# A change to a kernel

A Trainium2 kernel in Tile. Each change is traced through the code before it is run; then its result is given, and at the end why.

## The inputs

From the reference program:

~~~python
kernel_name = 'mk_conv_preact_d2_conv_nchw32_4fd965'
def setup_inputs(seed: int = 0):
    np.random.seed(seed)
    _w = jnp.asarray
    def _rec_inputs():
        import jax
        import jax.numpy as jnp
        _gk = jax.random.key(seed)
        x = -0.00033 + 1 * jax.random.normal(jax.random.fold_in(_gk, 1), (8, 32, 252, 252), jnp.float32)
        return x
    x = _rec_inputs()
    def _L0_conv_setup():
        import jax, jax.numpy as jnp
        import numpy as np
        key = jax.random.key(seed)
        k1, k2 = jax.random.split(key)
        x = jax.random.normal(k1, (8, 32, 252, 252), dtype=jnp.float32)
        weight = jax.random.normal(k2, (32, 32, 5, 5), dtype=jnp.float32)
        return {'x': x, 'weight': weight}
    _L0_conv_all = _L0_conv_setup()
    _L0_conv_in = {k: v for k, v in _L0_conv_all.items() if k in ('weight', )}
    del _L0_conv_all
    def _L1_conv_setup():
        import jax, jax.numpy as jnp
        import numpy as np
        key = jax.random.key(seed)
        k1, k2 = jax.random.split(key)
        x = jax.random.normal(k1, (8, 32, 252, 252), dtype=jnp.float32)
        weight = jax.random.normal(k2, (32, 32, 5, 5), dtype=jnp.float32)
        return {'x': x, 'weight': weight}
    _L1_conv_all = _L1_conv_setup()
    _L1_conv_in = {k: v for k, v in _L1_conv_all.items() if k in ('weight', )}
    del _L1_conv_all
    return {
        "x": x,
        "L0_conv_weight": _L0_conv_in["weight"],
        "L1_conv_weight": _L1_conv_in["weight"],
    }
~~~

## The kernel

This version passes the check below. Lines that stand in the diff are not repeated here, as marked.

~~~python
from contextlib import ExitStack
import concourse.bass as bass
import concourse.tile as tile
from concourse import mybir
from concourse.masks import make_identity
from concourse._compat import with_exitstack
F32 = mybir.dt.float32
BF16 = mybir.dt.bfloat16
# ... lines 9 to 17 stand in the diff
    B, C, H, W = x.shape
    K = w0.shape[1]
    assert (C, K, H, W) == (32, 5, 252, 252)
    NB = H // 2
# ... lines 22 to 28 stand in the diff
    NPIX = NB * NB
    PIECE = 1134
# ... lines 31 to 37 stand in the diff
    vpool = ctx.enter_context(tc.tile_pool(name="vpool", bufs=1))
    cpool = ctx.enter_context(tc.tile_pool(name="cpool", bufs=2))
    wpool = ctx.enter_context(tc.tile_pool(name="wpool", bufs=3))
    opool = ctx.enter_context(tc.tile_pool(name="opool", bufs=2))
# ... lines 42 to 205 stand in the diff
        v.tensor_add(u[:, 1], u[:, 3], g1)
# ... lines 207 to 378 stand in the diff
    import concourse.bacc as _bacc
    import concourse.tile as _tile
    from concourse import mybir as _mybir
    from concourse.bass_utils import run_bass_kernel_spmd as _run
    laid = {
        "x": _np.ascontiguousarray(inputs["x"]),
        "L0_conv_weight": _np.ascontiguousarray(_np.transpose(inputs["L0_conv_weight"], (1, 2, 3, 0))),
        "L1_conv_weight": _np.ascontiguousarray(_np.transpose(inputs["L1_conv_weight"], (1, 2, 3, 0))),
    }
    nc = _bacc.Bacc("TRN2", target_bir_lowering=False, num_devices=1)
    arrays, args = {}, []
    for name, a in laid.items():
        arrays[f"in_{name}_dram"] = a
        args.append(nc.dram_tensor(f"in_{name}_dram", a.shape, _mybir.dt.from_np(a.dtype), kind="ExternalInput").ap())
    for i, (shape, dtype) in enumerate(_OUTS):
        dt = _mybir.dt.from_np(_np.dtype(dtype))
        args.append(nc.dram_tensor(f"out_{i}_dram", shape, dt, kind="ExternalOutput").ap())
    with _tile.TileContext(nc) as tc:
        tile_conv_preact_x2(tc, *args)
    r = _run(nc, [arrays], core_ids=[0])
    got = tuple(r.results[0][f"out_{i}_dram"] for i in range(len(_OUTS)))
    return got[0]
~~~

## The check

Each version is built for the chip and then run in the instruction-level simulator with its race detector on. The run must end, and the outputs must be finite and agree with the reference within bounds. A version can fail by a data race, a semaphore race, a deadlock, NaN or inf, wrong values, a read of memory that it has not written, or a refusal by the build. The simulator fills memory that was never written with NaN and refuses most reads of bytes that still belong to an earlier tile. Tile gives a tile its slot at its first write; tiles of one tag take their slots in the order in which the code first writes them, while other ready work may be reordered; a deadlock over slots is found when the kernel is built.

## Change 1, to the kernel above

~~~diff
--- before.py
+++ after.py
@@ -9,9 +9,11 @@
 AF = mybir.ActivationFunctionType
 ALU = mybir.AluOpType
 AX = mybir.AxisListType
+E = mybir.EngineType
 P = 128
 Q = 32
 EPS = 1e-5
+SLOT = 15.3
 @with_exitstack
 def tile_conv_preact_x2(ctx: ExitStack, tc: tile.TileContext, x: bass.AP, w0: bass.AP, w1: bass.AP, out: bass.AP):
     nc = tc.nc
@@ -22,7 +24,6 @@
     NT = 4
     ROWS = 4 * NT
     NCH = 8
-    HALF = 10
     WIN = (NB + 2, NB + 3)
     WOUT = (NB, NB + 1)
     WMAX = WIN[1]
@@ -31,7 +32,7 @@
     NPIECE = NPIX // PIECE
     NU = 6 * 3 * P
     const = ctx.enter_context(tc.tile_pool(name="const", bufs=1))
-    xpool = ctx.enter_context(tc.tile_pool(name="xpool", bufs=3))
+    xpool = ctx.enter_context(tc.tile_pool(name="xpool", bufs=2))
     spool = ctx.enter_context(tc.tile_pool(name="spool", bufs=2))
     ypool = ctx.enter_context(tc.tile_pool(name="ypool", bufs=9))
     tpool = ctx.enter_context(tc.tile_pool(name="tpool", bufs=5))
@@ -42,164 +43,204 @@
     small = ctx.enter_context(tc.tile_pool(name="small", bufs=2))
     dram = ctx.enter_context(tc.tile_pool(name="dram", bufs=1, space=bass.MemoryType.DRAM))
     psum = ctx.enter_context(tc.tile_pool(name="psum", bufs=4, space=bass.MemoryType.PSUM))
+    V, A, G, T, S = nc.vector, nc.scalar, nc.gpsimd, nc.tensor, nc.sync
+    stt = V.scalar_tensor_tensor
+    table = []
+    def at(t: float, fn, *args, **kw):
+        table.append((t, len(table), fn, args, kw))
     def ps_tile(name: str):
         return psum.tile([P, 2, 512], F32, tag="ps", name=name)
     def quad(cp: int, rp: int) -> slice:
         q = 2 * cp + rp
         return slice(q * Q, (q + 1) * Q)
+    quads = [(cp, rp) for cp in range(2) for rp in range(2)]
     halves = [slice(0, 64), slice(64, 128)]
-    copy = nc.scalar.copy
     def runs(rows):
         got = []
-        for at, r in enumerate(rows):
+        for i, r in enumerate(rows):
             if got and r == got[-1][1] + 2 * got[-1][2]:
                 got[-1][2] += 1
             else:
-                got.append([at, r, 1])
+                got.append([i, r, 1])
         return got
     def image_row(r: int) -> int:
         if r < 0:
             return -r if r == -1 else 0
         return {252: 250, 253: 249, 254: 2, 255: 3, 256: 3}.get(r, r)
-    xs = {}
+    xs, xtail = {}, {}
     def load(b: int, c: int, h: int):
-        t = xpool.tile([P, HALF, 256], F32, tag="xs", name=f"xs_{b}_{c}_{h}")
-        q0 = c * ROWS + h * 8
-        for cp in range(2):
-            for rp in range(2):
-                rows = [image_row(2 * (q0 + i) - 3 + rp) for i in range(HALF)]
-                for at, r, n in runs(rows):
-                    nc.sync.dma_start(
-                        t[quad(cp, rp), at : at + n, 1 - cp : 1 - cp + W], x[b, :, r : r + 2 * n - 1 : 2, :]
-                    )
-        copy(t[0:64, :, 0:255:254], t[0:64, :, 2:251:248])
-        copy(t[64:128, :, 252:253], t[64:128, :, 250:251])
-        copy(t[64:128, :, 254:255], t[64:128, :, 2:3])
-        xs[b, c, h] = t
-    wraw = []
-    for l, w in enumerate((w0, w1)):
-        t = ypool.tile([P, K, K, C], F32, tag="y", name=f"wraw{l}")
+        if h == 2:
+            t = xtail[b] = small.tile([P, 2, 256], F32, tag="xtail", name=f"xtail_{b}")
+            lo, n = 0, 2
+        else:
+            if h == 0:
+                xs[b, c] = xpool.tile([P, ROWS, 256], F32, tag="xs", name=f"xs_{b}_{c}")
+            t = xs[b, c]
+            lo, n = 8 * h, 8
+        q0 = c * ROWS + 8 * h
+        for cp, rp in quads:
+            rows = [image_row(2 * (q0 + i) - 3 + rp) for i in range(n)]
+            for i, r, m in runs(rows):
+                S.dma_start(
+                    t[quad(cp, rp), lo + i : lo + i + m, 1 - cp : 1 - cp + W], x[b, :, r : r + 2 * m - 1 : 2, :]
+                )
+    def borders(b: int, c: int, h: int):
+        t = xtail[b] if h == 2 else xs[b, c][:, 8 * h : 8 * h + 8]
+        G.tensor_copy(t[0:64, :, 0:255:254], t[0:64, :, 2:251:248])
+        G.tensor_copy(t[64:128, :, 252:253], t[64:128, :, 250:251])
+        G.tensor_copy(t[64:128, :, 254:255], t[64:128, :, 2:3])
+    def parts(c: int):
+        return (0, 1, 2) if c == NCH - 1 else (0, 1)
+    ident = const.tile([P, P], F32, tag="ident", name="ident")
+    member = const.tile([P, C // 2], F32, tag="member", name="member")
+    member2 = const.tile([P, C // 2], F32, tag="member2", name="member2")
+    avg = {}
+    coef = const.tile([P, 5], F32, tag="coef", name="coef")
+    eye = const.tile([P, Q], F32, tag="eye", name="eye")
+    resid = const.tile([P, 6, Q], F32, tag="resid", name="resid")
+    def matrices():
+        avg_yy = const.tile([P, 4, C // 2, 2], F32, tag="avg_yy", name="avg_yy")
+        avg_sy = const.tile([P, 4, C // 2, 2], F32, tag="avg_sy", name="avg_sy")
+        avg_ss = const.tile([P, C // 2, 8], F32, tag="avg_ss", name="avg_ss")
+        V.tensor_reduce(member, ident.rearrange("p (g j) -> p g j", j=8), axis=AX.X, op=ALU.add)
         for q in range(4):
-            nc.scalar.dma_start(t[q * Q : (q + 1) * Q], w)
-        wraw.append(t)
-    ident = const.tile([P, P], F32, tag="ident", name="ident")
-    make_identity(nc, ident)
-    member = const.tile([P, C // 2], F32, tag="member", name="member")
-    avg_yy = const.tile([P, 4, C // 2, 2], F32, tag="avg_yy", name="avg_yy")
-    avg_sy = const.tile([P, 4, C // 2, 2], F32, tag="avg_sy", name="avg_sy")
-    avg_ss = const.tile([P, C // 2, 8], F32, tag="avg_ss", name="avg_ss")
-    nc.vector.tensor_reduce(member, ident.rearrange("p (g j) -> p g j", j=8), axis=AX.X, op=ALU.add)
-    for q in range(4):
-        for e in range(2):
-            nc.vector.tensor_scalar(avg_sy[:, q, :, e], member, 1.0 / 8, None, ALU.mult)
-    for j in range(8):
-        nc.vector.tensor_scalar(avg_ss[:, :, j], member, 1.0 / 8, None, ALU.mult)
-    member2 = const.tile([P, C // 2], F32, tag="member2", name="member2")
-    nc.vector.tensor_reduce(
-        member2, ident.rearrange("p (q g e) -> p g q e", q=4, e=2), axis=AX.XY, op=ALU.add
-    )
-    for q in range(4):
-        for e in range(2):
-            nc.vector.tensor_scalar(avg_yy[:, q, :, e], member2, 1.0 / 8, None, ALU.mult)
-    avg_yy = avg_yy.rearrange("p q g e -> p (q g e)")
-    avg_sy = avg_sy.rearrange("p q g e -> p (q g e)")
-    avg_ss = avg_ss.rearrange("p g j -> p (g j)")
-    coef = const.tile([P, 5], F32, tag="coef", name="coef")
-    for i, v in enumerate((1.0, -3.0, 3.0, 6.0, -1.0)):
-        nc.vector.memset(coef[:, i : i + 1], v)
-    def stats_tile(b: int, l: int):
+            for e in range(2):
+                V.tensor_scalar(avg_sy[:, q, :, e], member, 1.0 / 8, None, ALU.mult)
+        for j in range(8):
+            V.tensor_scalar(avg_ss[:, :, j], member, 1.0 / 8, None, ALU.mult)
+        V.tensor_reduce(member2, ident.rearrange("p (q g e) -> p g q e", q=4, e=2), axis=AX.XY, op=ALU.add)
+        for q in range(4):
+            for e in range(2):
+                V.tensor_scalar(avg_yy[:, q, :, e], member2, 1.0 / 8, None, ALU.mult)
+        avg["yy"] = avg_yy.rearrange("p q g e -> p (q g e)")
+        avg["sy"] = avg_sy.rearrange("p q g e -> p (q g e)")
+        avg["ss"] = avg_ss.rearrange("p g j -> p (g j)")
+        for i, v in enumerate((1.0, -3.0, 3.0, 6.0, -1.0)):
+            V.memset(coef[:, i : i + 1], v)
+    GR = ((0.25, -1 / 6, -1 / 6, 1 / 24, 1 / 24, 0.0), (0.0, -1 / 6, 1 / 6, 1 / 12, -1 / 12, 0.0))
+    def residual(eng):
+        V.tensor_reduce(eye, ident.rearrange("p (q o) -> p o q", o=Q), axis=AX.X, op=ALU.add)
+        for cp, rp in quads:
+            for k in range(6):
+                eng.tensor_scalar(resid[quad(cp, rp), k, :], eye[quad(cp, rp), :], GR[1 - rp][k], None, ALU.mult)
+    stats, norm = {}, {}
+    def begin_sums(b: int, l: int):
         n = (NPIECE, NCH)[l]
-        return (
+        stats[b, l] = (
             small.tile([P, 2, n], F32, tag=f"acc{l}", name=f"acc_{b}_{l}"),
             small.tile([P, 1], F32, tag=f"negk{l}", name=f"negk_{b}_{l}"),
         )
-    stats, norm = {}, {}
-    def sums(b: int, l: int, i: int, n: int, src, same, junk):
+    def first_sum(b: int, l: int, i: int, n: int, src, junk, reduce: bool = False):
         if i == 0:
-            stats[b, l] = stats_tile(b, l)
+            begin_sums(b, l)
         acc, negk = stats[b, l]
-        nc.scalar.activation(same, src, AF.Identity, accum_out=acc[:, 0, i : i + 1])
+        if reduce:
+            V.tensor_reduce(acc[:, 0, i : i + 1], src, axis=AX.X, op=ALU.add)
+        else:
+            A.activation(junk, src, AF.Identity, accum_out=acc[:, 0, i : i + 1])
         if i == 0:
-            nc.vector.tensor_scalar(negk, acc[:, 0, 0:1], -1.0 / n, None, ALU.mult)
-        nc.scalar.activation(junk, src, AF.Square, bias=negk, accum_out=acc[:, 1, i : i + 1])
-    def input_stats(b: int, i: int):
+            V.tensor_scalar(negk, acc[:, 0, 0:1], -1.0 / n, None, ALU.mult)
+    def second_sum(b: int, l: int, i: int, src, junk):
+        acc, negk = stats[b, l]
+        A.activation(junk, src, AF.Square, bias=negk, accum_out=acc[:, 1, i : i + 1])
+    pieces = {}
+    def load_piece(b: int, i: int):
         src = x[b].rearrange("ch h w -> (ch h w)").rearrange("(p n) -> p n", p=P)
-        t = spool.tile([P, PIECE], F32, tag="st", name=f"st_{b}_{i}")
-        nc.sync.dma_start(t, src[:, i * PIECE : (i + 1) * PIECE])
-        sums(b, 0, i, PIECE, t, t, t)
-    def finish_stats(b: int, l: int):
+        if b == 0:
+            t = ypool.tile([P, PIECE], F32, tag="y", name=f"st_{b}_{i}")
+        else:
+            t = spool.tile([P, PIECE], F32, tag="st", name=f"st_{b}_{i}")
+        S.dma_start(t, src[:, i * PIECE : (i + 1) * PIECE])
+        pieces[b, i] = t
+    def piece_sums(b: int, i: int, reduce: bool = False):
+        t = pieces.pop((b, i))
+        first_sum(b, 0, i, PIECE, t, t, reduce)
+        second_sum(b, 0, i, t, t)
+    def tiny(name: str, b: int, l: int, n: int = 1):
+        return small.tile([P, n], F32, tag=name, name=f"{name}_{b}_{l}")
+    chain = {}
+    def moments(b: int, l: int):
         acc, negk = stats.pop((b, l))
-        own, other = ((avg_ss, avg_sy), (avg_yy, None))[l]
-        def s(name: str, n: int = 1):
-            return small.tile([P, n], F32, tag=name, name=f"{name}_{b}_{l}")
-        tot = s("tot", 2)
-        nc.vector.tensor_reduce(tot, acc, axis=AX.X, op=ALU.add)
-        mv = s("mv", 2)
-        nc.vector.tensor_scalar(mv, tot, 1.0 / NPIX, None, ALU.mult)
-        dk = s("dk")
-        nc.vector.tensor_add(dk, mv[:, 0:1], negk)
-        nvar = s("nvar")
-        nc.vector.scalar_tensor_tensor(nvar, dk, dk, mv[:, 1:2], ALU.mult, ALU.subtract)
+        tot = tiny("tot", b, l, 2)
+        V.tensor_reduce(tot, acc, axis=AX.X, op=ALU.add)
+        mv = tiny("mv", b, l, 2)
+        V.tensor_scalar(mv, tot, 1.0 / NPIX, None, ALU.mult)
+        dk = tiny("dk", b, l)
+        V.tensor_add(dk, mv[:, 0:1], negk)
+        nvar = tiny("nvar", b, l)
+        stt(nvar, dk, dk, mv[:, 1:2], ALU.mult, ALU.subtract)
+        chain[b, l] = [mv, nvar]
+    def group_mean(b: int, l: int):
+        mv = chain[b, l][0]
         pm = ps_tile(f"pm_{b}_{l}")
-        nc.tensor.matmul(pm[:, 0, 0:1], own, mv[:, 0:1], start=True, stop=True)
-        if other is not None:
-            nc.tensor.matmul(pm[:, 1, 0:1], other, mv[:, 0:1], start=True, stop=True)
-        mean = s("mean", 2)
-        n = 1 if other is None else 2
-        nc.vector.tensor_copy(mean[:, 0:n], pm[:, 0:n, 0])
-        dev = s("dev")
-        nc.vector.tensor_sub(dev, mv[:, 0:1], mean[:, 0:1])
-        sq = s("sq")
-        nc.vector.scalar_tensor_tensor(sq, dev, dev, nvar, ALU.mult, ALU.subtract)
+        T.matmul(pm[:, 0, 0:1], avg[("ss", "yy")[l]], mv[:, 0:1], start=True, stop=True)
+        if l == 0:
+            T.matmul(pm[:, 1, 0:1], avg["sy"], mv[:, 0:1], start=True, stop=True)
+        chain[b, l].append(pm)
+    def deviations(b: int, l: int):
+        mv, nvar, pm = chain[b, l]
+        n = 2 - l
+        mean = tiny("mean", b, l, 2)
+        V.tensor_copy(mean[:, 0:n], pm[:, 0:n, 0])
+        m = tiny(f"means{l}", b, l, 5)
+        V.tensor_scalar(m, coef, mean[:, n - 1 : n], None, ALU.mult)
+        dev = tiny("dev", b, l)
+        V.tensor_sub(dev, mv[:, 0:1], mean[:, 0:1])
+        sq = tiny("sq", b, l)
+        stt(sq, dev, dev, nvar, ALU.mult, ALU.subtract)
+        norm[b, l] = [None, m]
+        chain[b, l] = [sq]
+    def group_var(b: int, l: int):
         pv = ps_tile(f"pv_{b}_{l}")
-        nc.tensor.matmul(pv[:, 0, 0:1], own if other is None else other, sq, start=True, stop=True)
-        var = s("var")
-        nc.vector.tensor_scalar(var, pv[:, 0, 0:1], EPS, None, ALU.add)
-        std = s("std")
-        nc.scalar.activation(std, var, AF.Sqrt)
-        inv = s("inv")
-        nc.vector.reciprocal(inv, std)
-        fix = s("fix")
-        nc.vector.tensor_mul(fix, inv, inv)
-        nc.vector.tensor_mul(fix, fix, var)
-        nc.vector.tensor_scalar(fix, fix, -0.5, 1.5, ALU.mult, ALU.add)
-        rstd = s(f"rstd{l}")
-        nc.vector.tensor_mul(rstd, inv, fix)
-        m = s(f"means{l}", 5)
-        nc.vector.tensor_scalar(m, coef, mean[:, n - 1 : n], None, ALU.mult)
-        norm[b, l] = (rstd, m)
-    eye = const.tile([P, Q], F32, tag="eye", name="eye")
-    nc.vector.tensor_reduce(eye, ident.rearrange("p (q o) -> p o q", o=Q), axis=AX.X, op=ALU.add)
-    G = ((0.25, -1 / 6, -1 / 6, 1 / 24, 1 / 24, 0.0), (0.0, -1 / 6, 1 / 6, 1 / 12, -1 / 12, 0.0))
-    resid = const.tile([P, 6, Q], F32, tag="resid", name="resid")
-    for cp in range(2):
-        for rp in range(2):
-            for k in range(6):
-                nc.vector.tensor_scalar(
-                    resid[quad(cp, rp), k, :], eye[quad(cp, rp), :], G[1 - rp][k], None, ALU.mult
-                )
-    udram = []
-    scaled = {}
-    def transform_weights(l: int):
+        T.matmul(pv[:, 0, 0:1], avg[("sy", "yy")[l]], chain[b, l][0], start=True, stop=True)
+        chain[b, l] = [pv]
+    def variance(b: int, l: int):
+        var = tiny("var", b, l)
+        V.tensor_scalar(var, chain[b, l][0][:, 0, 0:1], EPS, None, ALU.add)
+        std = tiny("std", b, l)
+        A.activation(std, var, AF.Sqrt)
+        chain[b, l] = [var, std]
+    def inverse(b: int, l: int):
+        var, std = chain.pop((b, l))
+        inv = tiny("inv", b, l)
+        V.reciprocal(inv, std)
+        fix = tiny("fix", b, l)
+        V.tensor_mul(fix, inv, inv)
+        V.tensor_mul(fix, fix, var)
+        V.tensor_scalar(fix, fix, -0.5, 1.5, ALU.mult, ALU.add)
+        rstd = tiny(f"rstd{l}", b, l)
+        V.tensor_mul(rstd, inv, fix)
+        norm[b, l][0] = rstd
+    def finish_stats(t: float, b: int, l: int):
+        at(t, moments, b, l)
+        at(t + 0.95, group_mean, b, l)
+        at(t + 1.8, deviations, b, l)
+        at(t + 3.5, group_var, b, l)
+        at(t + 4.6, variance, b, l)
+        at(t + 5.8, inverse, b, l)
+    udram, uraw, wraw, scaled = {}, {}, {}, {}
+    def load_weights(l: int, eng):
+        t = ypool.tile([P, K, K, C], F32, tag="y", name=f"wraw{l}")
+        for q in range(4):
+            eng.dma_start(t[q * Q : (q + 1) * Q], (w0, w1)[l])
+        wraw[l] = t
+    def transform_weights(l: int, v):
         blocks = ypool.tile([P, 3, 3, P], F32, tag="y", name=f"blocks{l}")
-        nc.vector.memset(blocks, 0.0)
-        for cp in range(2):
-            for rp in range(2):
-                for cq in range(2):
-                    for rq in range(2):
-                        rr = [i for i in range(3) if 0 <= 2 * i - rp + rq < K]
-                        cc = [i for i in range(3) if 0 <= 2 * i - cp + cq < K]
-                        a, e = 2 * rr[0] - rp + rq, 2 * cc[0] - cp + cq
-                        n, m = len(rr), len(cc)
-                        at = (2 * cq + rq) * Q
-                        for i in range(n):
-                            nc.vector.tensor_copy(
-                                blocks[quad(cp, rp), rr[0] + i, cc[0] : cc[0] + m, at : at + Q],
-                                wraw[l][quad(cp, rp), a + 2 * i, e : e + 2 * m - 1 : 2, :],
-                            )
-        u = wpool.tile([P, 6, 3, P], F32, tag="u", name=f"u_{l}")
+        v.memset(blocks, 0.0)
+        for cp, rp in quads:
+            for cq, rq in quads:
+                rr = [i for i in range(3) if 0 <= 2 * i - rp + rq < K]
+                cc = [i for i in range(3) if 0 <= 2 * i - cp + cq < K]
+                a, e = 2 * rr[0] - rp + rq, 2 * cc[0] - cp + cq
+                n, m = len(rr), len(cc)
+                to = (2 * cq + rq) * Q
+                for i in range(n):
+                    v.tensor_copy(
+                        blocks[quad(cp, rp), rr[0] + i, cc[0] : cc[0] + m, to : to + Q],
+                        wraw[l][quad(cp, rp), a + 2 * i, e : e + 2 * m - 1 : 2, :],
+                    )
+        u = wpool.tile([P, 6, 3, P], F32, tag="u", name=f"uraw{l}")
         g2, g1, g0 = (blocks[:, i] for i in range(3))
-        v = nc.vector
         v.tensor_scalar(u[:, 0], g0, 0.25, None, ALU.mult)
         v.tensor_copy(u[:, 5], g2)
         v.tensor_add(u[:, 3], g0, g2)
@@ -207,172 +248,251 @@
         v.tensor_scalar(u[:, 1], u[:, 1], -1 / 6, None, ALU.mult)
         v.tensor_sub(u[:, 2], g1, u[:, 3])
         v.tensor_scalar(u[:, 2], u[:, 2], 1 / 6, None, ALU.mult)
-        v.scalar_tensor_tensor(g0, g2, 4.0, g0, ALU.mult, ALU.add)
-        v.scalar_tensor_tensor(u[:, 3], g1, 2.0, g0, ALU.mult, ALU.add)
+        v.tensor_scalar(g2, g2, 4.0, None, ALU.mult)
+        v.tensor_add(g0, g0, g2)
+        v.tensor_scalar(g1, g1, 2.0, None, ALU.mult)
+        v.tensor_add(u[:, 3], g0, g1)
         v.tensor_scalar(u[:, 3], u[:, 3], 1 / 24, None, ALU.mult)
-        v.scalar_tensor_tensor(u[:, 4], g1, -2.0, g0, ALU.mult, ALU.add)
+        v.tensor_sub(u[:, 4], g0, g1)
         v.tensor_scalar(u[:, 4], u[:, 4], 1 / 24, None, ALU.mult)
+        uraw[l] = u
+    def keep_weights(l: int):
         d = dram.tile([P, NU], F32, tag=f"ud{l}", name=f"ud{l}")
-        nc.scalar.dma_start(d, u.rearrange("p k c q -> p (k c q)"))
-        udram.append(d)
-        scaled[0, l] = u
+        A.dma_start(d, uraw[l].rearrange("p k c q -> p (k c q)"))
+        udram[l] = d
     def fetch_weights(b: int, l: int):
         u = wpool.tile([P, 6, 3, P], F32, tag="u", name=f"u_{b}_{l}")
-        nc.sync.dma_start(u.rearrange("p k c q -> p (k c q)"), udram[l])
+        S.dma_start(u.rearrange("p k c q -> p (k c q)"), udram[l])
         scaled[b, l] = u
+    def add_residual(eng, u, ks):
+        for cp, rp in quads:
+            to = (2 * (1 - cp) + (1 - rp)) * Q
+            dst = u[quad(cp, rp), ks, 1 + cp, to : to + Q]
+            eng.tensor_add(dst, dst, resid[quad(cp, rp), ks])
     def scale_weights(b: int, l: int):
-        u = scaled[b, l]
-        flat = u.rearrange("p k c q -> p (k c q)")
-        nc.scalar.activation(flat, flat, AF.Copy, scale=norm[b, l][0])
-        for cp in range(2):
-            for rp in range(2):
-                at = (2 * (1 - cp) + (1 - rp)) * Q
-                dst = u[quad(cp, rp), :, 1 + cp, at : at + Q]
-                nc.gpsimd.tensor_add(dst, dst, resid[quad(cp, rp)])
+        flat = scaled[b, l].rearrange("p k c q -> p (k c q)")
+        A.activation(flat, flat, AF.Copy, scale=norm[b, l][0])
+    def first_weights():
+        u = scaled[0, 0] = wpool.tile([P, 6, 3, P], F32, tag="u", name="u_0_0")
+        for ks in (slice(2, 5, 2), slice(1, 4, 2), slice(0, 6, 5)):
+            V.tensor_scalar(u[:, ks], uraw[0][:, ks], norm[0, 0][0], None, ALU.mult)
+            add_residual(V, u, ks)
     ts = {}
     ytile, ytail = {}, {}
-    def transform(b: int, l: int, c: int):
+    def transform(t0: float, b: int, l: int, c: int, late: float = 0):
         wi = WIN[l]
-        v = vpool.tile([P, ROWS, wi], F32, tag="v", name=f"v_{b}_{l}_{c}")
-        u1 = vpool.tile([P, NT, wi], F32, tag="u1", name=f"u1_{b}_{l}_{c}")
-        u2 = vpool.tile([P, NT, wi], F32, tag="u2", name=f"u2_{b}_{l}_{c}")
-        stt = nc.vector.scalar_tensor_tensor
-        if l == 0:
-            for h in range(2):
-                t = xs.pop((b, c, h))[:, :, 0:256:2]
-                nc.vector.tensor_sub(v[:, 8 * h : 8 * h + 8], t[:, 2:10], t[:, 0:8])
-                for i, u in ((1, u1), (2, u2)):
-                    stt(u[:, 2 * h : 2 * h + 2], t[:, i : i + 5 : 4], -4.0, t[:, i + 2 : i + 7 : 4], ALU.mult, ALU.add)
-        else:
-            t = ytile[b, c]
-            nxt = ytile[b, c + 1] if c + 1 < NCH else ytail[b]
-            nc.vector.tensor_sub(v[:, 0 : ROWS - 2], t[:, 2:ROWS], t[:, 0 : ROWS - 2])
-            nc.vector.tensor_sub(v[:, ROWS - 2 : ROWS], nxt[:, 0:2], t[:, ROWS - 2 : ROWS])
+        got = {}
+        def differences():
+            v = vpool.tile([P, ROWS, wi], F32, tag="v", name=f"v_{b}_{l}_{c}")
+            u1 = vpool.tile([P, NT, wi], F32, tag="u1", name=f"u1_{b}_{l}_{c}")
+            u2 = vpool.tile([P, NT, wi], F32, tag="u2", name=f"u2_{b}_{l}_{c}")
+            if l == 0:
+                t = xs.pop((b, c))[:, :, 0:256:2]
+                nxt = (xs[b, c + 1] if c + 1 < NCH else xtail[b])[:, :, 0:256:2]
+            else:
+                t = ytile[b, c]
+                nxt = ytile[b, c + 1] if c + 1 < NCH else ytail[b]
+            V.tensor_sub(v[:, 0 : ROWS - 2], t[:, 2:ROWS], t[:, 0 : ROWS - 2])
             stt(u1, t[:, 1:ROWS:4], -4.0, t[:, 3:ROWS:4], ALU.mult, ALU.add)
             stt(u2[:, 0 : NT - 1], t[:, 2 : ROWS - 4 : 4], -4.0, t[:, 4:ROWS:4], ALU.mult, ALU.add)
+            V.tensor_sub(v[:, ROWS - 2 : ROWS], nxt[:, 0:2], t[:, ROWS - 2 : ROWS])
             stt(u2[:, NT - 1], t[:, ROWS - 2], -4.0, nxt[:, 0], ALU.mult, ALU.add)
-        t24 = tpool.tile([P, 2, NT, wi], F32, tag="t", name=f"t24_{b}_{l}_{c}")
-        t13 = tpool.tile([P, 2, NT, wi], F32, tag="t", name=f"t13_{b}_{l}_{c}")
-        t05 = tpool.tile([P, NT, 2, wi], F32, tag="t", name=f"t05_{b}_{l}_{c}")
-        vt = v.rearrange("p (t i) w -> p t i w", i=4)
-        nc.vector.tensor_sub(t24[:, 0], u2, u1)
-        stt(t24[:, 1], vt[:, :, 1], -2.0, vt[:, :, 2], ALU.mult, ALU.add)
-        stt(t13[:, 0], u2, norm[b, l][1][:, 3:4], u1, ALU.add, ALU.add)
-        stt(t13[:, 1], vt[:, :, 1], 2.0, vt[:, :, 2], ALU.mult, ALU.add)
-        stt(t05, vt[:, :, 0:2], -4.0, vt[:, :, 2:4], ALU.mult, ALU.add)
-        ts[b, l, c] = (t24, t13, t05)
-    def conv(b: int, l: int, c: int):
+            got.update(v=v.rearrange("p (t i) w -> p t i w", i=4), u1=u1, u2=u2)
+        def points24():
+            t = tpool.tile([P, 2, NT, wi], F32, tag="t", name=f"t24_{b}_{l}_{c}")
+            V.tensor_sub(t[:, 0], got["u2"], got["u1"])
+            stt(t[:, 1], got["v"][:, :, 1], -2.0, got["v"][:, :, 2], ALU.mult, ALU.add)
+            ts[b, l, c] = {0: t}
+        def points13():
+            t = tpool.tile([P, 2, NT, wi], F32, tag="t", name=f"t13_{b}_{l}_{c}")
+            stt(t[:, 0], got["u2"], norm[b, l][1][:, 3:4], got["u1"], ALU.add, ALU.add)
+            stt(t[:, 1], got["v"][:, :, 1], 2.0, got["v"][:, :, 2], ALU.mult, ALU.add)
+            ts[b, l, c][1] = t
+        def points05():
+            t = tpool.tile([P, NT, 2, wi], F32, tag="t", name=f"t05_{b}_{l}_{c}")
+            stt(t, got["v"][:, :, 0:2], -4.0, got["v"][:, :, 2:4], ALU.mult, ALU.add)
+            ts[b, l, c][2] = t
+        at(t0, differences)
+        at(t0 + 3.6, points24)
+        at(t0 + 4.9 + late, points13)
+        at(t0 + 6.2, points05)
+    def conv(t0: float, b: int, l: int, c: int, nth: int):
         wo = WOUT[l]
         n = NT * wo
-        t24, t13, t05 = ts.pop((b, l, c))
-        u = scaled[b, l]
-        m = norm[b, l][1]
-        stt = nc.vector.scalar_tensor_tensor
-        def products(ks, rhs, name):
-            ps = ps_tile(f"{name}_{b}_{l}_{c}")
-            for e, k in enumerate(ks):
-                dst = ps[:, e, 0:n].rearrange("p (t w) -> p t w", t=NT)
-                for i in range(3):
-                    nc.tensor.matmul(
-                        dst, u[:, k, 2 - i, :], rhs[e][:, :, i : i + wo], start=(i == 0), stop=(i == 2)
-                    )
-            return ps
-        y = ypool.tile([P, ROWS, (WMAX, wo)[l]], F32, tag="y", name=f"y_{b}_{l}_{c}")
-        cols = slice(1, 1 + wo) if l == 0 else slice(0, wo)
-        def yrow(i: int):
-            return y[:, i:ROWS:4, cols]
+        got = {}
+        def product(k: int):
+            which, e = {2: (0, 0), 4: (0, 1), 1: (1, 0), 3: (1, 1), 0: (2, 0), 5: (2, 1)}[k]
+            if e == 0:
+                got[which] = ps_tile(f"m{which}_{b}_{l}_{c}")
+            ps, u, t = got[which], scaled[b, l], ts[b, l, c][which]
+            rhs = t[:, :, e] if which == 2 else t[:, e]
+            dst = ps[:, e, 0:n].rearrange("p (t w) -> p t w", t=NT)
+            for i in range(3):
+                T.matmul(dst, u[:, k, 2 - i, :], rhs[:, :, i : i + wo], start=(i == 0), stop=(i == 2))
         def rows(a):
             return a.rearrange("p (t w) -> p t w", t=NT)
-        ps24 = products((2, 4), (t24[:, 0], t24[:, 1]), "m24")
-        d = cpool.tile([P, 2, n], F32, tag="d", name=f"d_{b}_{l}_{c}")
-        nc.scalar.activation(d[:, 0], ps24[:, 0, 0:n], AF.Identity, bias=m[:, 1:2])
-        nc.scalar.activation(d[:, 1], ps24[:, 1, 0:n], AF.Identity, bias=m[:, 0:1])
-        ps13 = products((1, 3), (t13[:, 0], t13[:, 1]), "m13")
-        s = vpool.tile([P, 2, n], F32, tag="s", name=f"s_{b}_{l}_{c}")
-        nc.vector.tensor_add(s, ps13[:, :, 0:n], d)
-        nc.vector.tensor_sub(d, ps13[:, :, 0:n], d)
-        stt(yrow(1), rows(d[:, 1]), 2.0, rows(d[:, 0]), ALU.mult, ALU.add)
-        stt(yrow(2), rows(s[:, 1]), 4.0, rows(s[:, 0]), ALU.mult, ALU.add)
-        nc.vector.tensor_add(s[:, 0], s[:, 0], s[:, 1])
-        stt(d[:, 0], d[:, 1], 8.0, d[:, 0], ALU.mult, ALU.add)
-        ps05 = products((0, 5), (t05[:, :, 0], t05[:, :, 1]), "m05")
-        stt(yrow(0), rows(ps05[:, 0, 0:n]), m[:, 2:3], rows(s[:, 0]), ALU.add, ALU.add)
-        stt(yrow(3), rows(ps05[:, 1, 0:n]), m[:, 3:4], rows(d[:, 0]), ALU.add, ALU.add)
-        if l == 0:
-            keep(b, c, y)
-        else:
-            store(b, c, y)
-    def keep(b: int, c: int, y):
-        ytile[b, c] = y
+        def yrow(i: int):
+            cols = slice(1, 1 + wo) if l == 0 else slice(0, wo)
+            return got["y"][:, i:ROWS:4, cols]
+        def evacuate(e: int):
+            if e == 0:
+                got["d"] = cpool.tile([P, 2, n], F32, tag="d", name=f"d_{b}_{l}_{c}")
+            m = norm[b, l][1]
+            A.activation(got["d"][:, e], got[0][:, e, 0:n], AF.Identity, bias=m[:, (1, 0)[e] : (2, 1)[e]])
+        def sums():
+            got["s"] = vpool.tile([P, 2, n], F32, tag="s", name=f"s_{b}_{l}_{c}")
+            V.tensor_add(got["s"], got[1][:, :, 0:n], got["d"])
+        def differences():
+            V.tensor_sub(got["d"], got[1][:, :, 0:n], got["d"])
+        def middle():
+            s, d = got["s"], got["d"]
+            got["y"] = ypool.tile([P, ROWS, (WMAX, wo)[l]], F32, tag="y", name=f"y_{b}_{l}_{c}")
+            if l == 0:
+                ytile[b, c] = got["y"]
+            stt(yrow(1), rows(d[:, 1]), 2.0, rows(d[:, 0]), ALU.mult, ALU.add)
+            stt(yrow(2), rows(s[:, 1]), 4.0, rows(s[:, 0]), ALU.mult, ALU.add)
+            V.tensor_add(s[:, 0], s[:, 0], s[:, 1])
+            stt(d[:, 0], d[:, 1], 8.0, d[:, 0], ALU.mult, ALU.add)
+        def outer():
+            m = norm[b, l][1]
+            stt(yrow(0), rows(got[2][:, 0, 0:n]), m[:, 2:3], rows(got["s"][:, 0]), ALU.add, ALU.add)
+            stt(yrow(3), rows(got[2][:, 1, 0:n]), m[:, 3:4], rows(got["d"][:, 0]), ALU.add, ALU.add)
+        for i, k in enumerate((2, 4, 1, 3, 0, 5)):
+            at(t0 + 2.55 * i, product, k)
+        at(t0 + 3.5, evacuate, 0)
+        at(t0 + 6.2, evacuate, 1)
+        at(t0 + 10.2, sums)
+        at(t0 + 11.4, differences)
+        at(t0 + 12.6, middle)
+        at(t0 + SLOT, outer)
+        (keep if l == 0 else store)(t0 + SLOT + 1.5, b, c, got)
+    def keep(t0: float, b: int, c: int, got):
         lo, hi = (1 if c == 0 else 0), (ROWS - 1 if c == NCH - 1 else ROWS)
-        inner = y[:, lo:hi, 1 : 1 + NB]
-        junk = vpool.tile([P, ROWS, NB], BF16, tag="junk", name=f"junk_{b}_{c}")
-        sums(b, 1, c, (hi - lo) * NB, inner, junk[:, lo:hi], junk[:, lo:hi])
-        copy(y[:, :, 0:1], y[:, :, 1:2])
-        copy(y[0:64, :, NB + 1 : NB + 2], y[0:64, :, NB : NB + 1])
-        copy(y[64:128, :, NB + 1 : NB + 2], y[64:128, :, NB - 1 : NB])
-        copy(y[:, :, NB + 2 : NB + 3], y[:, :, 2:3])
-        if c == 0:
-            copy(y[:, 0, :], y[:, 1, :])
-            t = small.tile([P, 2, WMAX], F32, tag="ytail", name=f"ytail_{b}")
-            copy(t, y[:, 2:4, :])
-            ytail[b] = t
-        if c == NCH - 1:
-            for cp in range(2):
-                copy(y[quad(cp, 0), ROWS - 1, :], y[quad(cp, 0), ROWS - 2, :])
-                copy(y[quad(cp, 1), ROWS - 1, :], y[quad(cp, 1), ROWS - 3, :])
-    def store(b: int, c: int, y):
-        for h in range(2):
-            o = opool.tile([P, 4, 2 * WOUT[1]], F32, tag="o", name=f"o_{b}_{c}_{h}")
+        def stat(which: int):
+            src = got["y"][:, lo:hi, 1 : 1 + NB]
+            if which == 0:
+                got["junk"] = vpool.tile([P, ROWS, NB], BF16, tag="junk", name=f"junk_{b}_{c}")
+                first_sum(b, 1, c, (hi - lo) * NB, src, got["junk"][:, lo:hi])
+            else:
+                second_sum(b, 1, c, src, got["junk"][:, lo:hi])
+        def reflect():
+            y, copy = got["y"], A.copy
+            copy(y[:, :, 0:1], y[:, :, 1:2])
+            copy(y[0:64, :, NB + 1 : NB + 2], y[0:64, :, NB : NB + 1])
+            copy(y[64:128, :, NB + 1 : NB + 2], y[64:128, :, NB - 1 : NB])
+            copy(y[:, :, NB + 2 : NB + 3], y[:, :, 2:3])
+            if c == 0:
+                copy(y[:, 0, :], y[:, 1, :])
+                t = ytail[b] = small.tile([P, 2, WMAX], F32, tag="ytail", name=f"ytail_{b}")
+                copy(t, y[:, 2:4, :])
+            if c == NCH - 1:
+                for cp in range(2):
+                    copy(y[quad(cp, 0), ROWS - 1, :], y[quad(cp, 0), ROWS - 2, :])
+                    copy(y[quad(cp, 1), ROWS - 1, :], y[quad(cp, 1), ROWS - 3, :])
+        at(t0, stat, 0)
+        at(t0 + 2.7, stat, 1)
+        at(t0 + 5.5, reflect)
+    def store(t0: float, b: int, c: int, got):
+        def interleave(h: int):
+            o = got["o", h] = opool.tile([P, 4, 2 * WOUT[1]], F32, tag="o", name=f"o_{b}_{c}_{h}")
             for s in range(2):
                 for cp in range(2):
-                    copy(o[halves[s], :, cp::2], y[halves[cp], 8 * h + 4 * s : 8 * h + 4 * s + 4, :])
+                    A.copy(o[halves[s], :, cp::2], got["y"][halves[cp], 8 * h + 4 * s : 8 * h + 4 * s + 4, :])
+        def send(h: int):
+            o = got.pop(("o", h))
             for s in range(2):
                 for rp in range(2):
                     r = 2 * (c * ROWS + 8 * h + 4 * s) - 1 + rp
                     use = [i for i in range(4) if 0 <= r + 2 * i < H]
                     if not use:
                         continue
-                    i, n = use[0], len(use)
+                    i, m = use[0], len(use)
                     q = 2 * s + rp
-                    nc.scalar.dma_start(
-                        out[b, :, r + 2 * i : r + 2 * i + 2 * n - 1 : 2, :],
-                        o[q * Q : (q + 1) * Q, i : i + n, 1 : 1 + W],
+                    S.dma_start(
+                        out[b, :, r + 2 * i : r + 2 * i + 2 * m - 1 : 2, :], o[q * Q : (q + 1) * Q, i : i + m, 1 : 1 + W]
                     )
+        at(t0, interleave, 0)
+        at(t0 + 2.7, send, 0)
+        at(t0 + 5.0, interleave, 1)
+        at(t0 + 7.7, send, 1)
     order = []
     for k in range(B * NCH + NCH):
         if k < B * NCH:
             order.append((k // NCH, 0, k % NCH))
         if k >= NCH:
             order.append((k // NCH - 1, 1, k % NCH))
-    firsts = [n for n in order if n[1] == 0]
-    def prepare(b: int, l: int, c: int):
-        if c == 0:
-            finish_stats(b, l)
-            if b:
-                fetch_weights(b, l)
-            scale_weights(b, l)
-        transform(b, l, c)
-        if l == 0:
-            i = firsts.index((b, l, c))
-            if i + 1 < len(firsts):
-                nb, _, ncx = firsts[i + 1]
-                for h in range(2):
-                    load(nb, ncx, h)
-            if b + 1 < B and c < 7:
+    slot = {n: i for i, n in enumerate(order)}
+    inputs = [(b, c) for b in range(B) for c in range(NCH)]
+    t0 = -100.0
+    at(t0, load_weights, 0, A)
+    for i in range(9):
+        at(t0, load_piece, 0, i)
+    at(t0, make_identity, nc, ident)
+    at(t0 + 0.5, matrices)
+    at(t0 + 1, piece_sums, 0, 0)
+    at(t0 + 2, transform_weights, 0, V)
+    for i in range(1, 4):
+        at(t0 + 2 * i + 5, piece_sums, 0, i)
+        at(t0 + 2 * i + 5.5, load_piece, 0, i + 8)
+    for i in range(4, NPIECE):
+        at(t0 + 2 * i + 5, piece_sums, 0, i, True)
+        if i + 8 < NPIECE:
+            at(t0 + 2 * i + 5.5, load_piece, 0, i + 8)
+    t0 = -60.0
+    at(t0, residual, G)
+    for i in range(2):
+        for h in range(2):
+            at(t0 + i, load, *inputs[i], h)
+            at(t0 + i + 0.5, borders, *inputs[i], h)
+    at(t0 + 2, load_weights, 1, S)
+    t0 = -20.0
+    finish_stats(t0, 0, 0)
+    at(t0 + 8, first_weights)
+    transform(t0 + 10, *order[0])
+    for h in range(2):
+        at(t0 + 14, load, *inputs[2], h)
+        at(t0 + 25, borders, *inputs[2], h)
+    at(t0 + 10, keep_weights, 0)
+    at(t0 + 11, transform_weights, 1, G)
+    at(t0 + 12, keep_weights, 1)
+    for i, (b, l, c) in enumerate(order):
+        t0 = i * SLOT
+        conv(t0, b, l, c, i)
+        if i + 1 < len(order):
+            transform(t0 + 1.6, *order[i + 1], late=2.5 if order[i + 1] in ((0, 1, 0), (B - 1, 1, 0)) else 0)
+            nb, nl, ncx = order[i + 1]
+            k = inputs.index((nb, ncx)) + 2
+            if nl == 0 and k < len(inputs):
+                for h in parts(inputs[k][1]):
+                    at(t0 + 4.0, load, *inputs[k], h)
+                    at(t0 + 15.5, borders, *inputs[k], h)
+        if l == 0 and b + 1 < B:
+            wide = 1 if b == 0 else 2
+            if c == 0:
+                at(t0 + 1.0, load_piece, b + 1, 0)
+                at(t0 + 1.0, load_piece, b + 1, 1)
+            if c < NPIECE // 2:
                 for j in range(2):
-                    input_stats(b + 1, 2 * c + j)
-    for i in range(NPIECE):
-        input_stats(0, i)
-    for h in range(2):
-        load(0, 0, h)
-    transform_weights(0)
-    transform_weights(1)
-    prepare(*order[0])
-    for i, n in enumerate(order):
-        if i + 1 < len(order):
-            prepare(*order[i + 1])
-        conv(*n)
+                    p = 2 * c + j
+                    t = t0 + (j * SLOT if wide == 2 else 2.7 * j) + 9.0
+                    at(t, piece_sums, b + 1, p)
+                    if p + 2 < NPIECE:
+                        at(t + 2.6, load_piece, b + 1, p + 2)
+            if c == 2:
+                at(t0 + 14, fetch_weights, b + 1, 0)
+            if c == NCH - 1:
+                finish_stats(t0 + 1.6, b + 1, 0)
+                at(t0 + 8.2, scale_weights, b + 1, 0)
+                at(t0 + 10.4, lambda b=b: add_residual(G, scaled[b + 1, 0], slice(0, 6)))
+        if l == 0 and c == NCH - 1:
+            t0 += SLOT
+            at(t0 + 0.3, fetch_weights, b, 1)
+            finish_stats(t0 + 6.4, b, 1)
+            at(t0 + 13.2, scale_weights, b, 1)
+            at(t0 + 15.4, lambda b=b: add_residual(G, scaled[b, 1], slice(0, 6)))
+    with tc.manual_schedule(engines={E.PE, E.DVE, E.Activation, E.Pool, E.SP}):
+        for _, _, fn, args, kw in sorted(table, key=lambda e: e[:2]):
+            fn(*args, **kw)
 _OUTS = [((8, 32, 252, 252), "float32")]
 def kernel(**inputs):
     import numpy as _np
~~~

### Trace

1. Hunks in order.
   - Header: adds `E` and `SLOT = 15.3`.
   - Constants: drops `HALF`.
   - Pools: `xpool` goes from bufs 3 to 2. Tag "xs" becomes `[P, 16, 256]`, and `small` gains tag "xtail".
   - Body: work becomes closures in `table`, sorted by time and run inside `tc.manual_schedule` for five engines.
   - `load` and `borders` are now separate calls. Borders move to `G.tensor_copy`.
   - The first image's pieces borrow tag "y". Weight transform 1 and the residual run on Pool. The first image's first-layer weights are scaled on `V` into a new "u" tile.
   - `transform` reads the next chunk's rows 0:2 from `xs[b, c + 1]` or `xtail`.
   - `conv`, `keep` and `store` are cut into timed parts. Output DMAs move to `S`.

2. Space is close, so it is added in bytes per partition, padded to 32.
   - const 3104; xpool 2 × 16384 = 32768; spool 2 × 4544 = 9088.
   - ypool 9 × 8256 = 74304; tpool 5 × 4128 = 20640.
   - vpool 8256 + 2 × 2080 + 4064 + 4032 = 20512; cpool 2 × 4064 = 8128.
   - wpool 3 × 9216 = 27648; opool 2 × 4064 = 8128.
   - small is about 2 × 3840 = 7680.
   - The sum is 212000. The Trainium skill's SBUF page gives about 208 KiB usable, which is 212992. It fits by about 1 KB, with a little doubt since that figure is approximate.

3. Tag "y" at the start: does the tenth tile close a cycle? At -100, wraw0 and pieces 0..8 make ten tiles for nine slots. Piece 8's DMA waits on SP. `piece_sums(0, 0)` runs on `A`, with only `negk` on `V`, and neither needs piece 8, so piece 0 frees a slot. blocks0 (on `V`) waits for piece 1, whose two sums are on `A` alone. Pieces 9 and 10 take the slots of pieces 2 and 3, also `A` only. After blocks0 has a slot, `V` finishes transform 0, which frees wraw0 and blocks0, and then does the reduce of piece 4. With slots coming from a free pool, no cycle forms.

4. Tag "y" later. At slot 8 (`t0` = 122.4), `differences` of (0,1,0) at +1.6 is the last read of y_0_0. y_1_0 is written at +12.6, giving 8 live. Slot 9's output tile makes 9 and is done at +21.8. The next "y" tile is written at +27.9. It closes.

5. Tag "u", three slots. uraw0, u_0_0 and uraw1 come first. The raw ones are last read at -10 and -8 by `keep_weights`. u_1_0 is fetched at 44.6, and u_0_1 at 122.7, after u_0_0's last matmul in slot 7. In the steady state, u_{b+1}_0 fetched at c == 2 is the third. It closes.

6. Tag "t", five slots. In a middle trip, t24' is written at +5.2, t13' at +6.5 and t05' at +7.8. The current t24, t13 and t05 are last read at +2.55, +7.65 and +12.75. At most four are live. PSUM has four two-bank tiles. m0 is free after +6.2, m1 after +11.4 and m2 at +15.3, which leaves room for pm and pv. No slot cycle.

7. Tag "xs", two slots. inputs[0] and inputs[1] load at -60 and -59. `transform(t0 + 10, *order[0])` with `t0 = -20.0` runs `differences` at -10 and is the last reader of xs[0,0]. `at(t0 + 14, load, *inputs[2], h)` falls at -6, so xs[0,2] takes xs[0,0]'s slot. Slot 0 loads inputs[3] at 4.0, after the `differences` at 1.6 that last reads xs[0,1]. The slots are sound.

8. Are borders written before their first read? The load of quadrant cp fills columns `1 - cp : 1 - cp + W`: 1..252 for partitions 0-63 and 0..251 for 64-127. The first reader takes `[:, :, 0:256:2]`, all 128 even columns since `WIN[0]` is 128. Columns 0 and 254 of the lower half, and 252 and 254 of the upper half, therefore come only from `borders`.

9. Times of `borders`.
   - inputs[0] at -59.5 and inputs[1] at -58.5, before -10: good.
   - Middle trip at slot i: borders of inputs[k] at +15.5. The next `differences` reading that tile as `nxt` comes at +16.9 or later: good.
   - inputs[2]: `at(t0 + 25, borders, *inputs[2], h)` with `t0 = -20.0` gives 5.0.
   - Its first reader is `transform(t0 + 1.6, *order[i + 1], ...)` at i = 0, order[1] = (0,0,1), whose `differences` is at 1.6.
   - There `nxt = (xs[b, c + 1] ...)[:, :, 0:256:2]` is xs[0,2], and `V.tensor_sub(v[:, ROWS - 2 : ROWS], nxt[:, 0:2], ...)` reads rows 0 and 1 in full. The second `stt` on `u2` reads row 0 too.

10. Could anything put the borders first? `sorted(table, key=lambda e: e[:2])` calls the 1.6 entry before the 5.0 entry, so in traced order the read has only the DMAs as writers. The border copies on `G` become later writes that must follow the read. The `late` argument delays only `points13`. `G` is also busy with `transform_weights(1, G)` from -9. The four border columns in rows 0 and 1 are unwritten in the tile xs[0,2], and their bytes last belonged to xs[0,0].

11. Remaining places. `moments(0, 1)` at 128.8 follows `stat` 1 of chunk 7 at 126.6. `points13` of (0,1,0) at 131.4 follows `deviations` at 130.6, which sets `norm[0, 1]`. `first_weights` at -12 follows `inverse` at -14.2. `sums` and `differences` in `conv` each take one PSUM input. Pool's new operands are all in SBUF. These close.

12. Weighing: the read of xs[0,2] before its borders is certain on every schedule, because the order is fixed by 1.6 < 5.0. No slot cycle was found at the build. Space is tight but sums within the limit. The forecast is a refused read of bytes that still belong to the earlier "xs" tile, in the second chunk's `differences`.

Verdict before the run: it reads memory that it has not written, or goes out of bounds (chance of passing: 6 in 100).

### Result

The version read memory that it had not written, or went out of bounds.

~~~text
RuntimeError: Attempt to read data for sbuf tensor xs_0_2_444 (id: 57) accessed memory that's potentially conflicting with
  - xs_0_0_282 (line 77, id: 34)
~~~

## Trying a fix

Steps 9 and 10 hold: xs_0_2 is read at 1.6, its borders follow at 5.0, and those bytes were xs_0_0's. A repair puts borders between -6 and 1.6. Likewise add_residual for (0,1,0) at 137.8 follows product(2) at 137.7, and for (7,1,0) too.

~~~diff
--- before.py
+++ after.py
@@ -452,5 +452,5 @@
     for h in range(2):
         at(t0 + 14, load, *inputs[2], h)
-        at(t0 + 25, borders, *inputs[2], h)
+        at(t0 + 21, borders, *inputs[2], h)
     at(t0 + 10, keep_weights, 0)
     at(t0 + 11, transform_weights, 1, G)
@@ -490,5 +490,5 @@
             finish_stats(t0 + 6.4, b, 1)
             at(t0 + 13.2, scale_weights, b, 1)
-            at(t0 + 15.4, lambda b=b: add_residual(G, scaled[b, 1], slice(0, 6)))
+            at(t0 + 14.4, lambda b=b: add_residual(G, scaled[b, 1], slice(0, 6)))
     with tc.manual_schedule(engines={E.PE, E.DVE, E.Activation, E.Pool, E.SP}):
         for _, _, fn, args, kw in sorted(table, key=lambda e: e[:2]):
~~~

Borders of xs_0_2 now stand at 1.0, after the load at -6 and before the read at 1.6. The second-layer residual stands at +14.4, after the scaling at +13.2 and before the first product at +15.3. No tile or byte is added. Pool waits for a load that needs only the read at -10, so no new cycle appears. The remaining risk is another fault that the early stop hid, over slots or races. Chance of passing: 86 in 100.

The patched version passed the check.

The run confirms that the borders at 1.0 cure the refused read. Neither hunk was run alone, so the fault at 137.8, found by arithmetic, is not proven by a run, and the patched version was not run on a chip. "needs only the read at -10" is too narrow: on SP the load also stands behind `load_weights` of layer 1, which needs a "y" slot. Neither move passes another Pool instruction, so the order on Pool stays as it was, and the patch gives up nothing of the change.

## Why change 1 failed

The rule comes from the code and the stated check: `sorted(table, key=lambda e: e[:2])` fixes the program order, and a read emitted before its producer is not made to wait for it. Before the change, `load` ended with its own border copies, and `scale_weights` ended with the residual add. A chip would be harmed too (not run): the emitted code reads the old border columns of the slot's earlier tile for rows 0 and 1.

The trace in hindsight. Steps 8 to 10 decided it, and they hold. The result confirms the slot reuse of step 7. Recounted, the sum of 212000 bytes holds. Step 11 misses one pair: the residual add of `scaled[b, 1]` against the first `product` of (0, 1, 0), and the last image has the same order. No message reports this, and the patched version moves that add ahead of the product together with the borders. The build got past space and slots, which settles the doubt in step 2 and bears out the absence of a build-time cycle in steps 3 to 6.

To carry over. When a kernel is rewritten as a table of timed closures, compute for each tile the time of every writer, hand-placed first trips included, and compare it with the first read that needs what that writer writes, counting the neighbour chunk that reads its first rows.
